# A change to a kernel

A Trainium2 kernel in Tile for eight cores. Each change is traced through the code before it is run; then its result is given, and at the end why.

## The reference

~~~python
import numpy as np
import jax
import jax.numpy as jnp
def _softmax(x, axis=-1):
    return jax.nn.softmax(x, axis=axis)
def _gelu(x):
    return jax.nn.gelu(x, approximate=True)
def _silu(x):
    return jax.nn.silu(x)
def _sigmoid(x):
    return jax.nn.sigmoid(x)
def _layernorm(x, axis=-1, eps=1e-05):
    m = jnp.mean(x, axis=axis, keepdims=True)
    v = jnp.var(x, axis=axis, keepdims=True)
    return (x - m) / jnp.sqrt(v + eps)
def _scatter_add(tgt, idx, src, axis=0):
    return tgt.at[idx].add(src)
def _segment_sum(src, seg, n):
    return jax.ops.segment_sum(src, seg, n)
kernel_name = 'mk_macaron_d1_jaxref_r8_aeec90'
def setup_float32(seed: int=0):
    np.random.seed(seed)
    _w = jnp.asarray
    def _L0_attn_setup():
        import jax, jax.numpy as jnp
        import numpy as np
        B, L, D, P = (4, 512, 128, 32)
        EPS = 1e-08
        def _feature_map(x):
            return jax.nn.elu(x) + 1.0
        key = jax.random.key(0)
        kx, kq, kk, kv, kp = jax.random.split(key, 5)
        x = jax.random.normal(kx, (B, L, D), dtype=jnp.float32)
        scale = 1.0 / np.sqrt(D)
        Wq = jax.random.uniform(kq, (D, D), jnp.float32, -scale, scale)
        Wk = jax.random.uniform(kk, (D, D), jnp.float32, -scale, scale)
        Wv = jax.random.uniform(kv, (D, D), jnp.float32, -scale, scale)
        g = jax.random.normal(kp, (D, P), dtype=jnp.float32)
        proj, _ = jnp.linalg.qr(g, mode='reduced')
        return {'x': x, 'Wq': Wq, 'Wk': Wk, 'Wv': Wv, 'proj': proj}
    _L0_attn_in = _L0_attn_setup()
    def _L0_ffn_setup():
        import jax, jax.numpy as jnp
        import numpy as np
        D_MODEL = 128
        D_FF = 512
        N_EXPERTS = 4
        key = jax.random.key(0)
        ks = jax.random.split(key, 8)
        s_in = 1.0 / np.sqrt(D_MODEL)
        s_ff = 1.0 / np.sqrt(D_FF)
        x = jax.random.normal(ks[0], (4, 256, D_MODEL), dtype=jnp.float32)
        W1 = jax.random.uniform(ks[1], (N_EXPERTS, D_MODEL, D_FF), jnp.float32, -s_in, s_in)
        b1 = jax.random.uniform(ks[2], (N_EXPERTS, D_FF), jnp.float32, -s_in, s_in)
        W2 = jax.random.uniform(ks[3], (N_EXPERTS, D_FF, D_MODEL), jnp.float32, -s_ff, s_ff)
        b2 = jax.random.uniform(ks[4], (N_EXPERTS, D_MODEL), jnp.float32, -s_ff, s_ff)
        Wg = jax.random.uniform(ks[5], (D_MODEL, N_EXPERTS), jnp.float32, -s_in, s_in)
        bg = jax.random.uniform(ks[6], (N_EXPERTS,), jnp.float32, -s_in, s_in)
        return {'x': x, 'W1': W1, 'b1': b1, 'W2': W2, 'b2': b2, 'Wg': Wg, 'bg': bg}
    _L0_ffn_in = _L0_ffn_setup()
    _d = {'L0_attn_x': _L0_attn_in['x'], 'L0_attn_Wq': _L0_attn_in['Wq'], 'L0_attn_Wk': _L0_attn_in['Wk'], 'L0_attn_Wv': _L0_attn_in['Wv'], 'L0_attn_proj': _L0_attn_in['proj'], 'L0_ffn_W1': _L0_ffn_in['W1'], 'L0_ffn_b1': _L0_ffn_in['b1'], 'L0_ffn_W2': _L0_ffn_in['W2'], 'L0_ffn_b2': _L0_ffn_in['b2'], 'L0_ffn_Wg': _L0_ffn_in['Wg'], 'L0_ffn_bg': _L0_ffn_in['bg']}
    _x0 = _d['L0_attn_x']
    _d['L0_attn_x'] = jax.random.normal(jax.random.fold_in(jax.random.key(0), 1), (2, 2048, 128), dtype=_x0.dtype)
    del _x0
    return _d
def reference_float32(L0_attn_x, L0_attn_Wq, L0_attn_Wk, L0_attn_Wv, L0_attn_proj, L0_ffn_W1, L0_ffn_b1, L0_ffn_W2, L0_ffn_b2, L0_ffn_Wg, L0_ffn_bg):
    def _L0_attn_ref(x, Wq, Wk, Wv, proj):
        import jax, jax.numpy as jnp
        import numpy as np
        B, L, D, P = (4, 512, 128, 32)
        EPS = 1e-08
        def _feature_map(x):
            return jax.nn.elu(x) + 1.0
        q = jnp.einsum('bld,ed->ble', x, Wq)
        k = jnp.einsum('bld,ed->ble', x, Wk)
        v = jnp.einsum('bld,ed->ble', x, Wv)
        q_prime = _feature_map(q @ proj)
        k_prime = _feature_map(k @ proj)
        kv = jnp.einsum('blp,bld->bpd', k_prime, v)
        num = jnp.einsum('blp,bpd->bld', q_prime, kv)
        z = 1.0 / (jnp.sum(q_prime, axis=-1, keepdims=True) + EPS)
        return num * z
    def _L0_ffn_ref(x, W1, b1, W2, b2, Wg, bg):
        import jax, jax.numpy as jnp
        import numpy as np
        D_MODEL = 128
        D_FF = 512
        N_EXPERTS = 4
        gate_logits = jnp.einsum('bld,de->ble', x, Wg) + bg
        idx = jnp.argmax(jax.nn.softmax(gate_logits, axis=-1), axis=-1)
        h = jnp.einsum('bld,edf->belf', x, W1) + b1[None, :, None, :]
        h = jax.nn.gelu(h, approximate=False)
        y = jnp.einsum('belf,efd->beld', h, W2) + b2[None, :, None, :]
        onehot = jax.nn.one_hot(idx, N_EXPERTS, dtype=x.dtype)
        out = jnp.einsum('beld,ble->bld', y, onehot)
        return out
    x = L0_attn_x
    x = x + 0.5 * _L0_ffn_ref(_layernorm(x, axis=-1), L0_ffn_W1, L0_ffn_b1, L0_ffn_W2, L0_ffn_b2, L0_ffn_Wg, L0_ffn_bg)
    x = x + _L0_attn_ref(_layernorm(x, axis=-1), L0_attn_Wq, L0_attn_Wk, L0_attn_Wv, L0_attn_proj)
    x = x + 0.5 * _L0_ffn_ref(_layernorm(x, axis=-1), L0_ffn_W1, L0_ffn_b1, L0_ffn_W2, L0_ffn_b2, L0_ffn_Wg, L0_ffn_bg)
    return x
_drawn_inputs = setup_float32
def setup_float32(seed=0):
    import zlib
    import numpy as np
    out = dict(_drawn_inputs(seed))
    spreads = {}
    factors = {}
    for name, (base, spread) in spreads.items():
        noise = np.random.default_rng([zlib.crc32(name.encode()), seed]).standard_normal(out[name].shape)
        drawn = base * np.exp(spread * noise) if base else spread * noise
        out[name] = jnp.asarray(drawn.astype(out[name].dtype))
    for name, factor in factors.items():
        out[name] = (out[name] * factor).astype(out[name].dtype)
    return out
def setup_inputs():
    return {k: jnp.asarray(v).astype(jnp.bfloat16) for k, v in setup_float32(0).items()}
def reference(**inputs):
    out = reference_float32(**{k: v.astype(jnp.float32) for k, v in inputs.items()})
    return jax.tree.map(lambda v: v.astype(jnp.bfloat16), out)
~~~

## The kernel

This version passes the check below.

~~~python
import numpy as np
import ml_dtypes
from concourse import bass, mybir
BF = mybir.dt.bfloat16
F32 = mybir.dt.float32
ALU = mybir.AluOpType
ACT = mybir.ActivationFunctionType
AX = mybir.AxisListType
PS = bass.MemoryType.PSUM
def input_shard_spec():
    return {"L0_attn_x": (None, ("core_a", "core_b", "hbm"), None)}
def _tables():
    ident = np.eye(128, dtype=np.float32)
    cen = np.eye(128, dtype=np.float32)
    cen[127, :] = -1.0
    cen[:, 127] = 0.0
    return np.concatenate([ident, cen], axis=1).astype(ml_dtypes.bfloat16)
def kernel(tc, ins, outs):
    nc = tc.nc
    out = outs[0]
    V, S, G, T = nc.vector, nc.scalar, nc.gpsimd, nc.tensor
    groups = [list(range(8))]
    with (
        tc.tile_pool(name="const", bufs=1) as cp,
        tc.tile_pool(name="work", bufs=2) as wp,
        tc.tile_pool(name="ps_y", bufs=1, space=PS) as py,
    ):
        ybank = [py.tile([128, 512], F32, name=f"ybank{i}") for i in range(2)]
        mbank = [py.tile([128, 512], F32, name=f"mbank{i}") for i in range(2)]
        hb = [py.tile([128, 1024], F32, name=f"hb{i}") for i in range(2)]
        ctr = {"y": 0, "m": 0, "h": 0, "c": 0}
        def hslot(n):
            ctr["h"] += 1
            return hb[ctr["h"] % 2][:, 0:n]
        def cslot():
            ctr["c"] += 1
            return (hb[0], hb[1], mbank[0], mbank[1])[ctr["c"] % 4][:, 0:512]
        def pmt(dt=F32):
            h = mbank[ctr["m"] % 2]
            ctr["m"] += 1
            return h[:] if dt == F32 else h[:].bitcast(BF)
        def yt():
            ctr["y"] += 1
            return ybank[ctr["y"] % 2][:, 0:256].rearrange("p (c d) -> p c d", c=2)
        tab_d = nc.inline_tensor(_tables(), name="tables")
        xin = cp.tile([128, 2, 2, 128], BF, name="xin")
        nc.sync.dma_start(out=xin[:, 0], in_=ins["L0_attn_x"][0].rearrange("(p c) d -> p c d", c=2))
        tab = cp.tile([128, 256], BF, name="tab")
        nc.sync.dma_start(out=tab[:], in_=tab_d[:, :])
        ident, cen = tab[:, 0:128], tab[:, 128:256]
        w1 = [cp.tile([128, 2, 512], BF, name=f"w1_{i}") for i in range(2)]
        w1p = cp.tile([128, 4, 512], BF, name="w1p")
        nc.sync.dma_start(out=w1[0][:], in_=ins["L0_ffn_W1"][0:2].rearrange("e d f -> d e f"))
        nc.sync.dma_start(out=w1[1][:], in_=ins["L0_ffn_W1"][2:4].rearrange("e d f -> d e f"))
        wsrc = cp.tile([128, 512], BF, name="wsrc")
        V.memset(wsrc[:], 0.0)
        actw = cp.tile([128, 8], F32, name="actw")
        S.activation(actw[:], wsrc[:, 0:8], ACT.Gelu)
        wgh = cp.tile([128, 2, 4], BF, name="wgh")
        V.memset(wgh[:], 0.0)
        xnT = [cp.tile([128, 256], BF, name=f"xnT{i}") for i in range(2)]
        for i in range(2):
            V.memset(xnT[i][:], 1.0)
        row0 = cp.tile([128, 128], BF, name="row0")
        V.memset(row0[:], 0.0)
        V.memset(row0[0:1], 1.0)
        b2r = cp.tile([128, 4, 128], BF, name="b2r")
        V.memset(b2r[:], 0.0)
        G.dma_start(out=xin[:, 1], in_=ins["L0_attn_x"][1].rearrange("(c p) d -> p c d", c=2))
        G.dma_start(out=w1p[127:128], in_=ins["L0_ffn_b1"][:, :].unsqueeze(0))
        wg = cp.tile([128, 4], BF, name="wg")
        nc.sync.dma_start(out=wg[:], in_=ins["L0_ffn_Wg"][:, :])
        nc.sync.dma_start(out=wgh[127:128, 0, :], in_=ins["L0_ffn_bg"][:].unsqueeze(0))
        w2 = [cp.tile([128, 2, 4, 128], BF, name=f"w2_{i}") for i in range(2)]
        nc.sync.dma_start(out=w2[0][:], in_=ins["L0_ffn_W2"][0:2].rearrange("e (p c) d -> p e c d", c=4))
        nc.sync.dma_start(out=b2r[0:1], in_=ins["L0_ffn_b2"][:, :].unsqueeze(0))
        nc.sync.dma_start(out=w2[1][:], in_=ins["L0_ffn_W2"][2:4].rearrange("e (p c) d -> p e c d", c=4))
        proj = cp.tile([128, 32], BF, name="proj")
        nc.sync.dma_start(out=proj[:], in_=ins["L0_attn_proj"][:, :])
        wqkv = cp.tile([128, 3, 128], BF, name="wqkv")
        for i, nm in enumerate(("Wk", "Wq", "Wv")):
            nc.sync.dma_start(out=wqkv[:, i], in_=ins["L0_attn_" + nm][:, :])
        mhalf = cp.tile([128, 2], F32, name="mhalf")
        G.memset(mhalf[:], -0.5)
        kfp = [cp.tile([128, 2, 128], BF, name=f"kfp{i}") for i in range(2)]
        for i in range(2):
            V.memset(kfp[i][:], 0.0)
        def warm(n, cols=512):
            p = hslot(512)
            for _ in range(n):
                T.matmul(p[:, 0:cols], lhsT=wsrc[:, 0:128], rhs=wsrc[:, 0:cols], start=True, stop=True)
        def stats1(x):
            st = wp.tile([128, 2, 6], F32, name="st")
            for c in range(2):
                V.bn_stats(st[:, c], x[:, c])
            return st
        def stats2(st):
            mv = wp.tile([128, 2, 2], F32, name="mv")
            for c in range(2):
                V.bn_aggr(mv[:, c], st[:, c])
            ve = wp.tile([128, 2], F32, name="ve")
            G.tensor_scalar(ve[:], mv[:, :, 1], 1e-5, None, ALU.add)
            rs = wp.tile([128, 2], F32, name="rs")
            G.tensor_tensor(rs[:], ve[:], mhalf[:], ALU.pow)
            return mv, rs
        def stats(x):
            return stats2(stats1(x))
        def apply(x, mv, rs):
            xn = wp.tile([128, 2, 128], BF, name="xn")
            for c in range(2):
                V.tensor_scalar(xn[:, c], x[:, c], mv[:, c, 0:1], rs[:, c : c + 1], ALU.subtract, ALU.mult)
            return xn
        def transposed(xn):
            pt = pmt(BF)
            for c in range(2):
                T.transpose(pt[:, c * 128 : (c + 1) * 128], xn[:, c], ident)
            return pt[:, 0:256]
        def evac_xnT(b, pt):
            V.tensor_copy(xnT[b][0:127], pt[0:127])
        gs = {}
        def W1(b, e, defer=False):
            hp = hslot(1024)
            for fc in range(4):
                T.matmul(hp[:, fc * 256 : (fc + 1) * 256], lhsT=w1p[:, e, fc::4], rhs=xnT[b][:], start=True, stop=True)
            g = wp.tile([128, 4, 256], BF, name=f"g{e}")
            def act():
                S.activation(g[:].rearrange("p a b -> p (a b)"), hp, ACT.Gelu)
            gs[b, e] = g
            if defer:
                return act
            act()
        def gate(b):
            xT = xnT[b]
            lg = pmt()
            for c in range(2):
                for k in range(2):
                    T.matmul(lg[:, c * 4 : c * 4 + 4], lhsT=xT[:, c * 128 : (c + 1) * 128], rhs=wgh[:, k], start=(k == 0), stop=(k == 1))
            lv = lg[:, 0:8].rearrange("p (c e) -> p c e", c=2)
            mx = wp.tile([128, 2], F32, name="mx")
            V.tensor_reduce(mx[:], lv, AX.X, ALU.max)
            m1 = wp.tile([128, 2, 4], F32, name="m1")
            V.tensor_tensor(m1[:], lv, mx[:].unsqueeze(2).broadcast_to([128, 2, 4]), ALU.is_ge)
            n = wp.tile([128, 2, 2], F32, name="n")
            G.tensor_scalar(n[:], m1[:, :, 1:3], -1.0, 1.0, ALU.mult, ALU.add)
            P = wp.tile([128, 2, 4], F32, name="P")
            G.memset(P[:, :, 0:1], 0.5)
            G.tensor_scalar(P[:, :, 1:2], m1[:, :, 0:1], -0.5, 0.5, ALU.mult, ALU.add)
            G.tensor_tensor(P[:, :, 2:3], P[:, :, 1:2], n[:, :, 0:1], ALU.mult)
            G.tensor_tensor(P[:, :, 3:4], P[:, :, 2:3], n[:, :, 1:2], ALU.mult)
            m = wp.tile([128, 2, 4], F32, name="m")
            G.tensor_tensor(m[:], m1[:], P[:], ALU.mult)
            return m
        def W2(b, e):
            yp = yt()
            g = gs[b, e]
            T.matmul(yp, lhsT=row0[:], rhs=b2r[:, e].unsqueeze(1).broadcast_to([128, 2, 128]), start=True, stop=False, skip_group_check=True)
            for c in range(2):
                for fc in range(4):
                    T.matmul(
                        yp[:, c],
                        lhsT=g[:, fc, c * 128 : (c + 1) * 128],
                        rhs=w2[e // 2][:, e % 2, fc],
                        start=False,
                        stop=(c == 1 and fc == 3),
                        skip_group_check=True,
                    )
            return yp
        def comb1(yp, e, m, acc, y, c):
            V.scalar_tensor_tensor(y[:, c], yp[:, c], m[:, c, e : e + 1], acc[:, c], ALU.mult, ALU.add)
        def comb(yp, e, m, acc, y):
            for c in range(2):
                comb1(yp, e, m, acc, y, c)
        def subm(x, mv, act):
            xc = wp.tile([128, 2, 128], BF, name="xc")
            for c in range(2):
                if act:
                    S.activation(xc[:, c], x[:, c], ACT.Identity, bias=mv[:, c, 0:1], scale=-1.0)
                else:
                    V.tensor_scalar(xc[:, c], x[:, c], mv[:, c, 0:1], -1.0, ALU.subtract, ALU.mult)
            return xc
        def qkv(pt, act):
            xT = wp.tile([128, 256], BF, name="xTa")
            if act:
                S.copy(xT[:], pt)
            else:
                V.tensor_copy(xT[:], pt)
            pp = pmt()
            kq = pp[:, 0:128].rearrange("p (s c k) -> p s c k", s=2, c=2)
            for c in range(2):
                T.matmul(kq[:, :, c, :], lhsT=xT[:, c * 128 : (c + 1) * 128], rhs=wall[:, 0:64].rearrange("p (s k) -> p s k", s=2), start=True, stop=True)
            vp = pmt()
            for c in range(2):
                T.matmul(vp[:, c * 128 : 128 + c * 128], lhsT=xT[:, c * 128 : (c + 1) * 128], rhs=wall[:, 64:192], start=True, stop=True)
            return pp, vp
        def feat_h(pp, rs, pool):
            hs = wp.tile([128, 2, 2, 32], F32, name="hs")
            V.tensor_tensor(
                hs[:],
                pp[:, 0:128].rearrange("p (s c k) -> p s c k", s=2, c=2),
                rs[:].unsqueeze(1).unsqueeze(3).broadcast_to([128, 2, 2, 32]),
                ALU.mult,
            )
            hf = hs[:].rearrange("p s c k -> p (s c k)")
            t = wp.tile([128, 128], F32, name="t")
            S.activation(t[:], hf, ACT.Tanh, scale=-0.5)
            rl = wp.tile([128, 2, 64], F32, name="rl")
            (G if pool else V).tensor_scalar(rl[:].rearrange("p s k -> p (s k)"), hf, 0.0, -1.0, ALU.max, ALU.add)
            return t, rl
        def feat_e(t):
            V.tensor_scalar(t[:], t[:], 0.0, 1.0, ALU.max, ALU.add)
            ek = wp.tile([128, 2, 64], F32, name="ek")
            V.reciprocal(ek[:, 0], t[:, 0:64])
            return ek
        def feat_x(ek, t):
            V.reciprocal(ek[:, 1], t[:, 64:128])
        def feat_k(b, ek, rl):
            V.scalar_tensor_tensor(
                kfp[b][:, :, 0:32],
                ek[:, 0].rearrange("p (c k) -> p c k", c=2), 2.0,
                rl[:, 0].rearrange("p (c k) -> p c k", c=2), ALU.mult, ALU.add,
            )
        def vals(vp, rs, act):
            v = wp.tile([128, 2, 128], BF, name="v")
            if act:
                for c in range(2):
                    S.mul(v[:, c], vp[:, c * 128 : 128 + c * 128], rs[:, c : c + 1])
            else:
                V.tensor_tensor(
                    v[:],
                    vp[:, 0:256].rearrange("p (c d) -> p c d", c=2),
                    rs[:].unsqueeze(2).broadcast_to([128, 2, 128]),
                    ALU.mult,
                )
            return v
        def kvmm(b, v):
            kv = pmt()
            for c in range(2):
                T.matmul(kv[:, 0:128], lhsT=kfp[b][:, c], rhs=v[:, c], start=(c == 0), stop=(c == 1))
            return kv
        def kvsend(b, kv, act):
            kvs = wp.tile([32, 128], BF, name="kvs")
            if act:
                S.copy(kvs[:], kv[0:32, 0:128])
            else:
                V.tensor_copy(kvs[:], kv[0:32, 0:128])
            inc = cc.remote_dma_broadcast_einops(every[b][:], kvs[:], remote_sem=cc.sems[b], repeat="R (h p) f -> S (R p) h f", sizes={"h": 2})
            cc.wait_inc(cc.sems[b], inc, acquire=[every[b][:]])
        def qfeat(ek, rl):
            qf = wp.tile([128, 4, 16], BF, name="qf")
            V.scalar_tensor_tensor(qf[:].rearrange("p a k -> p (a k)"), ek[:, 1], 2.0, rl[:, 1], ALU.mult, ALU.add)
            return qf
        def qrep(qf):
            qr = wp.tile([128, 4, 8, 16], BF, name="qr")
            V.tensor_copy(qr[:], qf[:].unsqueeze(2).broadcast_to([128, 4, 8, 16]))
            return qr
        def zsum(qf):
            z = wp.tile([128, 2], F32, name="z")
            V.tensor_reduce(z[:], qf[:].rearrange("p (c h) k -> p c (h k)", c=2), AX.X, ALU.add)
            return z
        def zeps(z):
            V.tensor_scalar(z[:], z[:], 1e-8, None, ALU.add)
        def zrec(z):
            V.reciprocal(z[:], z[:])
        def qtrans(qz, act):
            qT = wp.tile([128, 4, 128], BF, name="qT")
            pt = pmt(BF)
            for c in range(2):
                for h in range(2):
                    i = 2 * c + h
                    T.transpose(
                        pt[:, i * 128 : i * 128 + 128],
                        qz[:, i].rearrange("p r k -> p (r k)"),
                        ident,
                    )
            if act:
                S.copy(qT[:].rearrange("p a b -> p (a b)"), pt[:, 0:512])
            else:
                V.tensor_copy(qT[:].rearrange("p a b -> p (a b)"), pt[:, 0:512])
            return qT
        def attn_num(b, qT):
            nm = pmt()
            for c in range(2):
                for h in range(2):
                    T.matmul(nm[:, c * 128 : c * 128 + 128], lhsT=qT[:, 2 * c + h], rhs=every[b][:, h], start=(h == 0), stop=(h == 1))
            return nm[:, 0:256]
        def attn_add(nm, z, x, y, c):
            V.scalar_tensor_tensor(y[:, c], nm[:, c * 128 : (c + 1) * 128], z[:, c : c + 1], x[:, c], ALU.mult, ALU.add)
        def send_out(b):
            inc = cc.remote_dma_broadcast_einops(gat[:], x3[b][:].rearrange("p c d -> p (c d)"), remote_sem=cc.sems[2], repeat="R p f -> S p R f")
            cc.wait_inc(cc.sems[2], inc, acquire=[gat[:]])
            nc.sync.dma_start(out=out[b].rearrange("(r p c) d -> p r (c d)", r=8, c=2), in_=gat[:])
        def send_chunk(c):
            inc = cc.remote_dma_broadcast_einops(gac[c][:], x3[1][:, c], remote_sem=cc.sems[3 + c], repeat="R (p two) f -> S p R (two f)", sizes={"two": 2})
            cc.wait_inc(cc.sems[3 + c], inc, acquire=[gac[c][:]])
            nc.sync.dma_start(out=out[1].rearrange("(r c q two) d -> c q r (two d)", r=8, c=2, two=2)[c], in_=gac[c][:])
        def stats_c(x, c):
            st = wp.tile([128, 6], F32, name="stc")
            V.bn_stats(st[:], x[:, c])
            mv = wp.tile([128, 2], F32, name="mvc")
            V.bn_aggr(mv[:], st[:])
            ve = wp.tile([128, 1], F32, name="vec")
            G.tensor_scalar(ve[:], mv[:, 1:2], 1e-5, None, ALU.add)
            rs = wp.tile([128, 1], F32, name="rsc")
            G.tensor_tensor(rs[:], ve[:], mhalf[:, 0:1], ALU.pow)
            return mv, rs
        def apply_c(x, c, mv, rs):
            xn = wp.tile([128, 128], BF, name="xnc")
            V.tensor_scalar(xn[:], x[:, c], mv[:, 0:1], rs[:], ALU.subtract, ALU.mult)
            return xn
        def trans_c(xn, c):
            pt = pmt(BF)[:, 0:128]
            T.transpose(pt, xn[:], ident)
            return pt
        def evac_c(pt, c):
            V.tensor_copy(xnT[1][0:127, c * 128 : (c + 1) * 128], pt[0:127])
        def gate_c(c):
            lg = pmt()
            for k in range(2):
                T.matmul(lg[:, 0:4], lhsT=xnT[1][:, c * 128 : (c + 1) * 128], rhs=wgh[:, k], start=(k == 0), stop=(k == 1))
            mx = wp.tile([128, 1], F32, name="mxc")
            V.tensor_reduce(mx[:], lg[:, 0:4], AX.X, ALU.max)
            m1 = wp.tile([128, 4], F32, name="m1c")
            V.tensor_tensor(m1[:], lg[:, 0:4], mx[:].broadcast_to([128, 4]), ALU.is_ge)
            n = wp.tile([128, 2], F32, name="nc")
            G.tensor_scalar(n[:], m1[:, 1:3], -1.0, 1.0, ALU.mult, ALU.add)
            P = wp.tile([128, 4], F32, name="Pc")
            G.memset(P[:, 0:1], 0.5)
            G.tensor_scalar(P[:, 1:2], m1[:, 0:1], -0.5, 0.5, ALU.mult, ALU.add)
            G.tensor_tensor(P[:, 2:3], P[:, 1:2], n[:, 0:1], ALU.mult)
            G.tensor_tensor(P[:, 3:4], P[:, 2:3], n[:, 1:2], ALU.mult)
            m = wp.tile([128, 4], F32, name="mc")
            G.tensor_tensor(m[:], m1[:], P[:], ALU.mult)
            return m
        def W1c(e, c):
            hp = cslot()
            for fc in range(4):
                T.matmul(hp[:, fc * 128 : (fc + 1) * 128], lhsT=w1p[:, e, fc::4], rhs=xnT[1][:, c * 128 : (c + 1) * 128], start=True, stop=True)
            g = wp.tile([128, 4, 128], BF, name=f"gc{e}")
            S.activation(g[:].rearrange("p a b -> p (a b)"), hp, ACT.Gelu)
            gs[1, e, c] = g
        def W2c(e, c):
            ctr["y"] += 1
            yp = ybank[ctr["y"] % 2][:, 0:128]
            T.matmul(yp, lhsT=row0[:], rhs=b2r[:, e], start=True, stop=False)
            for fc in range(4):
                T.matmul(yp, lhsT=gs[1, e, c][:, fc], rhs=w2[e // 2][:, e % 2, fc], start=False, stop=(fc == 3))
            return yp
        def combc(yp, e, m, c, y):
            V.scalar_tensor_tensor(y[:, c], yp, m[:, e : e + 1], x2[1][:, c], ALU.mult, ALU.add)
        x1 = [cp.tile([128, 2, 128], F32, name=f"x1_{b}") for b in range(2)]
        x2 = [cp.tile([128, 2, 128], F32, name=f"x2_{b}") for b in range(2)]
        x3 = [cp.tile([128, 2, 128], BF, name=f"x3_{b}") for b in range(2)]
        every = [cp.tile([128, 2, 128], BF, name=f"every{b}") for b in range(2)]
        gat = cp.tile([128, 8, 256], BF, name="gat")
        gac = [cp.tile([64, 8, 256], BF, name=f"gac{c}") for c in range(2)]
        wall = cp.tile([128, 192], BF, name="wall")
        def center(e, pw):
            T.matmul(pw, lhsT=cen, rhs=w1[e // 2][:, e % 2], start=True, stop=True)
        def fill(n):
            warm(n)
        def body():
            warm(6)
            mv0, rs0 = stats(xin[:, 0])
            for e in range(2):
                pw = hslot(512)
                center(e, pw)
                S.copy(w1p[0:127, e], pw[0:127])
            xn0 = apply(xin[:, 0], mv0, rs0)
            pt0 = transposed(xn0)
            center(2, ybank[0][:])
            S.copy(w1p[0:127, 2], ybank[0][0:127])
            pg = pmt()
            T.matmul(pg[:, 0:4], lhsT=cen, rhs=wg[:], start=True, stop=True)
            evac_xnT(0, pt0)
            W1(0, 0)
            V.tensor_copy(wgh[0:127, 0], pg[0:127, 0:4])
            V.tensor_tensor(wgh[0:127, 1], pg[0:127, 0:4], wgh[0:127, 0], ALU.subtract)
            W1(0, 1)
            mv1, rs1 = stats(xin[:, 1])
            center(3, ybank[1][:])
            V.tensor_copy(w1p[0:127, 3], ybank[1][0:127])
            m0 = gate(0)
            W1(0, 2)
            y0 = W2(0, 0)
            xn1 = apply(xin[:, 1], mv1, rs1)
            pt1 = transposed(xn1)
            W1(0, 3)
            evac_xnT(1, pt1)
            pq = pmt()
            for i in range(2):
                T.matmul(pq[:, i * 32 : i * 32 + 32], lhsT=wqkv[:, i], rhs=proj[:], start=True, stop=True)
            comb(y0, 0, m0, xin[:, 0], x1[0])
            y1 = W2(0, 1)
            m1 = gate(1)
            V.tensor_scalar(wall[:, 0:64], pq[:, 0:64], -1.0, None, ALU.mult)
            W1(1, 0)
            comb(y1, 1, m0, x1[0], x1[0])
            y2 = W2(0, 2)
            pv = pmt(BF)
            T.transpose(pv[:, 0:128], wqkv[:, 2], ident)
            V.tensor_scalar(wall[:, 64:192], pv[:, 0:128], -1.0, None, ALU.mult)
            comb(y2, 2, m0, x1[0], x1[0])
            y3 = W2(0, 3)
            W1(1, 1)
            comb(y3, 3, m0, x1[0], x1[0])
            mv, rsA = stats(x1[0])
            xc = subm(x1[0], mv, False)
            y0 = W2(1, 0)
            W1(1, 2)
            pt = transposed(xc)
            comb1(y0, 0, m1, xin[:, 1], x1[1], 0)
            y1 = W2(1, 1)
            pp, vp = qkv(pt, False)
            g13 = W1(1, 3, True)
            comb1(y0, 0, m1, xin[:, 1], x1[1], 1)
            hA = feat_h(pp, rsA, True)
            g13()
            v = vals(vp, rsA, False)
            comb1(y1, 1, m1, x1[1], x1[1], 0)
            ek = feat_e(hA[0])
            rl = hA[1]
            y2 = W2(1, 2)
            feat_k(0, ek, rl)
            kv = kvmm(0, v)
            comb1(y1, 1, m1, x1[1], x1[1], 1)
            feat_x(ek, hA[0])
            kvsend(0, kv, True)
            y3 = W2(1, 3)
            qf = qfeat(ek, rl)
            qr = qrep(qf)
            comb(y2, 2, m1, x1[1], x1[1])
            qT0 = qtrans(qr, True)
            z0 = zsum(qf)
            comb(y3, 3, m1, x1[1], x1[1])
            zeps(z0)
            st1 = stats1(x1[1])
            zrec(z0)
            fill(3)
            mv, rsB = stats2(st1)
            xc = subm(x1[1], mv, True)
            nm = attn_num(0, qT0)
            attn_add(nm, z0, x1[0], x2[0], 0)
            attn_add(nm, z0, x1[0], x2[0], 1)
            pt = transposed(xc)
            stC = stats1(x2[0])
            mvC, rsC = stats2(stC)
            fill(2)
            pp, vp = qkv(pt, True)
            hB = feat_h(pp, rsB, True)
            v = vals(vp, rsB, True)
            fill(3)
            ek = feat_e(hB[0])
            rl = hB[1]
            feat_k(1, ek, rl)
            kv = kvmm(1, v)
            xn = apply(x2[0], mvC, rsC)
            pt = transposed(xn)
            kvsend(1, kv, True)
            evac_xnT(0, pt)
            W1(0, 0)
            m0 = gate(0)
            feat_x(ek, hB[0])
            qf = qfeat(ek, rl)
            qr = qrep(qf)
            W1(0, 1)
            qT1 = qtrans(qr, False)
            z1 = zsum(qf)
            zeps(z1)
            zrec(z1)
            y = W2(0, 0)
            nm = attn_num(1, qT1)
            W1(0, 2)
            attn_add(nm, z1, x1[1], x2[1], 0)
            mva, rsa = stats_c(x2[1], 0)
            attn_add(nm, z1, x1[1], x2[1], 1)
            mvb, rsb = stats_c(x2[1], 1)
            comb(y, 0, m0, x2[0], x2[0])
            y = W2(0, 1)
            xn = apply_c(x2[1], 0, mva, rsa)
            W1(0, 3)
            pta = trans_c(xn, 0)
            evac_c(pta, 0)
            comb(y, 1, m0, x2[0], x2[0])
            xn = apply_c(x2[1], 1, mvb, rsb)
            y = W2(0, 2)
            ptb = trans_c(xn, 1)
            evac_c(ptb, 1)
            W1c(0, 0)
            comb(y, 2, m0, x2[0], x2[0])
            ma = gate_c(0)
            W1c(1, 0)
            mb = gate_c(1)
            y = W2(0, 3)
            comb(y, 3, m0, x2[0], x3[0])
            send_out(0)
            W1c(2, 0)
            seq = [(0, 0), (1, 0), (2, 0), (3, 0), (0, 1), (1, 1), (2, 1), (3, 1)]
            for i, (e, c) in enumerate(seq):
                if i + 3 < len(seq):
                    W1c(*seq[i + 3])
                yp = W2c(e, c)
                combc(yp, e, (ma, mb)[c], c, x3[1] if e == 3 else x2[1])
                if (e, c) == (3, 0):
                    send_chunk(0)
            send_chunk(1)
        E = mybir.EngineType
        shared = [t[:] for t in (*every, gat, *gac)]
        with (
            tc.manual_schedule(engines={E.PE, E.DVE, E.Activation, E.Pool}),
            tc.collective(replica_groups=groups, shared_outs=shared, sems=5) as cc,
        ):
            body()
~~~

## The check

Each version is built for the chip and then run in the instruction-level simulator with its race detector on. The run must end, and the outputs must be finite and agree with the reference within bounds. A version can fail by a data race, a semaphore race, a deadlock, NaN or inf, wrong values, a read of memory that it has not written, or a refusal by the build. The simulator fills memory that was never written with NaN and refuses most reads of bytes that still belong to an earlier tile. Tile gives a tile its slot at its first write; tiles of one tag take their slots in the order in which the code first writes them, while other ready work may be reordered; a deadlock over slots is found when the kernel is built.

## Change 1, to the kernel above

~~~diff
--- before.py
+++ after.py
@@ -45,6 +45,7 @@
         tab_d = nc.inline_tensor(_tables(), name="tables")
         xin = cp.tile([128, 2, 2, 128], BF, name="xin")
         nc.sync.dma_start(out=xin[:, 0], in_=ins["L0_attn_x"][0].rearrange("(p c) d -> p c d", c=2))
+        nc.sync.dma_start(out=xin[:, 1], in_=ins["L0_attn_x"][1].rearrange("(c p) d -> p c d", c=2))
         tab = cp.tile([128, 256], BF, name="tab")
         nc.sync.dma_start(out=tab[:], in_=tab_d[:, :])
         ident, cen = tab[:, 0:128], tab[:, 128:256]
@@ -66,7 +67,6 @@
         V.memset(row0[0:1], 1.0)
         b2r = cp.tile([128, 4, 128], BF, name="b2r")
         V.memset(b2r[:], 0.0)
-        G.dma_start(out=xin[:, 1], in_=ins["L0_attn_x"][1].rearrange("(c p) d -> p c d", c=2))
         G.dma_start(out=w1p[127:128], in_=ins["L0_ffn_b1"][:, :].unsqueeze(0))
         wg = cp.tile([128, 4], BF, name="wg")
         nc.sync.dma_start(out=wg[:], in_=ins["L0_ffn_Wg"][:, :])
@@ -74,6 +74,8 @@
         w2 = [cp.tile([128, 2, 4, 128], BF, name=f"w2_{i}") for i in range(2)]
         nc.sync.dma_start(out=w2[0][:], in_=ins["L0_ffn_W2"][0:2].rearrange("e (p c) d -> p e c d", c=4))
         nc.sync.dma_start(out=b2r[0:1], in_=ins["L0_ffn_b2"][:, :].unsqueeze(0))
+        b2c = cp.tile([4, 128], BF, name="b2c")
+        nc.sync.dma_start(out=b2c[:], in_=ins["L0_ffn_b2"][:, :])
         nc.sync.dma_start(out=w2[1][:], in_=ins["L0_ffn_W2"][2:4].rearrange("e (p c) d -> p e c d", c=4))
         proj = cp.tile([128, 32], BF, name="proj")
         nc.sync.dma_start(out=proj[:], in_=ins["L0_attn_proj"][:, :])
@@ -82,6 +84,11 @@
             nc.sync.dma_start(out=wqkv[:, i], in_=ins["L0_attn_" + nm][:, :])
         mhalf = cp.tile([128, 2], F32, name="mhalf")
         G.memset(mhalf[:], -0.5)
+        Pt = cp.tile([128, 4, 4], F32, name="Pt")
+        G.memset(Pt[:, 0:2, 0:1], 0.5)
+        G.memset(Pt[:, 2:4, 0:1], 1.0)
+        xm = [cp.tile([128, 2, 256], BF, name=f"xm{i}") for i in range(2)]
+        mT = cp.tile([4, 256], BF, name="mT")
         kfp = [cp.tile([128, 2, 128], BF, name=f"kfp{i}") for i in range(2)]
         for i in range(2):
             V.memset(kfp[i][:], 0.0)
@@ -118,10 +125,10 @@
         def evac_xnT(b, pt):
             V.tensor_copy(xnT[b][0:127], pt[0:127])
         gs = {}
-        def W1(b, e, defer=False):
+        def W1(b, e, defer=False, src=None):
             hp = hslot(1024)
             for fc in range(4):
-                T.matmul(hp[:, fc * 256 : (fc + 1) * 256], lhsT=w1p[:, e, fc::4], rhs=xnT[b][:], start=True, stop=True)
+                T.matmul(hp[:, fc * 256 : (fc + 1) * 256], lhsT=w1p[:, e, fc::4], rhs=xnT[b][:] if src is None else src, start=True, stop=True)
             g = wp.tile([128, 4, 256], BF, name=f"g{e}")
             def act():
                 S.activation(g[:].rearrange("p a b -> p (a b)"), hp, ACT.Gelu)
@@ -150,6 +157,54 @@
             m = wp.tile([128, 2, 4], F32, name="m")
             G.tensor_tensor(m[:], m1[:], P[:], ALU.mult)
             return m
+        def gate01():
+            lg = pmt()
+            for i in range(4):
+                for k in range(2):
+                    T.matmul(lg[:, i * 4 : i * 4 + 4], lhsT=xnT[i // 2][:, (i % 2) * 128 : (i % 2 + 1) * 128], rhs=wgh[:, k], start=(k == 0), stop=(k == 1))
+            lv = lg[:, 0:16].rearrange("p (c e) -> p c e", c=4)
+            mx = wp.tile([128, 4], F32, name="mx4")
+            V.tensor_reduce(mx[:], lv, AX.X, ALU.max)
+            m1 = wp.tile([128, 4, 4], F32, name="m14")
+            V.tensor_tensor(m1[:], lv, mx[:].unsqueeze(2).broadcast_to([128, 4, 4]), ALU.is_ge)
+            n = wp.tile([128, 4, 3], F32, name="n4")
+            G.tensor_scalar(n[:], m1[:, :, 0:3], -1.0, 1.0, ALU.mult, ALU.add)
+            for e in range(3):
+                G.tensor_tensor(Pt[:, :, e + 1 : e + 2], Pt[:, :, e : e + 1], n[:, :, e : e + 1], ALU.mult)
+            m = wp.tile([128, 2, 4], F32, name="m")
+            G.tensor_tensor(m[:], m1[:, 0:2], Pt[:, 0:2], ALU.mult)
+            mb = wp.tile([128, 2, 4], BF, name="mb")
+            G.tensor_tensor(mb[:], m1[:, 2:4], Pt[:, 2:4], ALU.mult)
+            return m, mb
+        def maskrep(mb, i):
+            mr = pmt()
+            for e in range(2):
+                for c in range(2):
+                    o = e * 256 + c * 128
+                    T.matmul(mr[:, o : o + 128], lhsT=mb[:, c, 2 * i + e : 2 * i + e + 1].broadcast_to([128, 128]), rhs=ident, start=True, stop=True)
+            return mr
+        def xmask(mr, i):
+            V.tensor_tensor(xm[i][:], mr.rearrange("p (e t) -> p e t", e=2), xnT[1][:].unsqueeze(1).broadcast_to([128, 2, 256]), ALU.mult)
+        def maskT(mb):
+            pt = pmt()
+            for c in range(2):
+                T.matmul(pt[0:4, c * 128 : c * 128 + 128], lhsT=mb[:, c, :], rhs=ident, start=True, stop=True)
+            return pt
+        def bias_m(yp):
+            for c in range(2):
+                T.matmul(yp[:, c], lhsT=mT[:, c * 128 : (c + 1) * 128], rhs=b2c[:], start=(c == 0), stop=False, skip_group_check=True)
+        def W2m(yp, e):
+            g = gs[1, e]
+            for c in range(2):
+                for fc in range(4):
+                    T.matmul(
+                        yp[:, c],
+                        lhsT=g[:, fc, c * 128 : (c + 1) * 128],
+                        rhs=w2[e // 2][:, e % 2, fc],
+                        start=False,
+                        stop=(e == 3 and fc == 3),
+                        skip_group_check=True,
+                    )
         def W2(b, e):
             yp = yt()
             g = gs[b, e]
@@ -192,7 +247,7 @@
             for c in range(2):
                 T.matmul(vp[:, c * 128 : 128 + c * 128], lhsT=xT[:, c * 128 : (c + 1) * 128], rhs=wall[:, 64:192], start=True, stop=True)
             return pp, vp
-        def feat_h(pp, rs, pool):
+        def feat_h(pp, rs, ex):
             hs = wp.tile([128, 2, 2, 32], F32, name="hs")
             V.tensor_tensor(
                 hs[:],
@@ -201,10 +256,15 @@
                 ALU.mult,
             )
             hf = hs[:].rearrange("p s c k -> p (s c k)")
+            rl = wp.tile([128, 2, 64], F32, name="rl")
+            if ex:
+                ek = wp.tile([128, 2, 64], F32, name="ek")
+                S.activation(ek[:].rearrange("p s k -> p (s k)"), hf, ACT.Exp)
+                G.tensor_scalar(rl[:].rearrange("p s k -> p (s k)"), hf, 0.0, None, ALU.max)
+                return ek, rl
             t = wp.tile([128, 128], F32, name="t")
             S.activation(t[:], hf, ACT.Tanh, scale=-0.5)
-            rl = wp.tile([128, 2, 64], F32, name="rl")
-            (G if pool else V).tensor_scalar(rl[:].rearrange("p s k -> p (s k)"), hf, 0.0, -1.0, ALU.max, ALU.add)
+            G.tensor_scalar(rl[:].rearrange("p s k -> p (s k)"), hf, 0.0, -1.0, ALU.max, ALU.add)
             return t, rl
         def feat_e(t):
             V.tensor_scalar(t[:], t[:], 0.0, 1.0, ALU.max, ALU.add)
@@ -216,8 +276,8 @@
         def feat_k(b, ek, rl):
             V.scalar_tensor_tensor(
                 kfp[b][:, :, 0:32],
-                ek[:, 0].rearrange("p (c k) -> p c k", c=2), 2.0,
-                rl[:, 0].rearrange("p (c k) -> p c k", c=2), ALU.mult, ALU.add,
+                ek[:, 0].rearrange("p (c k) -> p c k", c=2), 1.0 if b else 2.0,
+                rl[:, 0].rearrange("p (c k) -> p c k", c=2), ALU.min if b else ALU.mult, ALU.add,
             )
         def vals(vp, rs, act):
             v = wp.tile([128, 2, 128], BF, name="v")
@@ -245,9 +305,9 @@
                 V.tensor_copy(kvs[:], kv[0:32, 0:128])
             inc = cc.remote_dma_broadcast_einops(every[b][:], kvs[:], remote_sem=cc.sems[b], repeat="R (h p) f -> S (R p) h f", sizes={"h": 2})
             cc.wait_inc(cc.sems[b], inc, acquire=[every[b][:]])
-        def qfeat(ek, rl):
+        def qfeat(b, ek, rl):
             qf = wp.tile([128, 4, 16], BF, name="qf")
-            V.scalar_tensor_tensor(qf[:].rearrange("p a k -> p (a k)"), ek[:, 1], 2.0, rl[:, 1], ALU.mult, ALU.add)
+            V.scalar_tensor_tensor(qf[:].rearrange("p a k -> p (a k)"), ek[:, 1], 1.0 if b else 2.0, rl[:, 1], ALU.min if b else ALU.mult, ALU.add)
             return qf
         def qrep(qf):
             qr = wp.tile([128, 4, 8, 16], BF, name="qr")
@@ -347,6 +407,8 @@
             return yp
         def combc(yp, e, m, c, y):
             V.scalar_tensor_tensor(y[:, c], yp, m[:, e : e + 1], x2[1][:, c], ALU.mult, ALU.add)
+        def preload(fn):
+            S.activation(actw[:], wsrc[:, 0:8], fn)
         x1 = [cp.tile([128, 2, 128], F32, name=f"x1_{b}") for b in range(2)]
         x2 = [cp.tile([128, 2, 128], F32, name=f"x2_{b}") for b in range(2)]
         x3 = [cp.tile([128, 2, 128], BF, name=f"x3_{b}") for b in range(2)]
@@ -359,114 +421,120 @@
         def fill(n):
             warm(n)
         def body():
-            warm(6)
+            warm(7)
             mv0, rs0 = stats(xin[:, 0])
-            for e in range(2):
-                pw = hslot(512)
-                center(e, pw)
-                S.copy(w1p[0:127, e], pw[0:127])
+            mv1, rs1 = stats(xin[:, 1])
+            pw = hslot(512)
+            center(0, pw)
+            S.copy(w1p[0:127, 0], pw[0:127])
             xn0 = apply(xin[:, 0], mv0, rs0)
             pt0 = transposed(xn0)
+            evac_xnT(0, pt0)
+            pw = hslot(512)
+            center(1, pw)
+            S.copy(w1p[0:127, 1], pw[0:127])
             center(2, ybank[0][:])
             S.copy(w1p[0:127, 2], ybank[0][0:127])
             pg = pmt()
             T.matmul(pg[:, 0:4], lhsT=cen, rhs=wg[:], start=True, stop=True)
-            evac_xnT(0, pt0)
             W1(0, 0)
             V.tensor_copy(wgh[0:127, 0], pg[0:127, 0:4])
             V.tensor_tensor(wgh[0:127, 1], pg[0:127, 0:4], wgh[0:127, 0], ALU.subtract)
+            xn1 = apply(xin[:, 1], mv1, rs1)
             W1(0, 1)
-            mv1, rs1 = stats(xin[:, 1])
+            pt1 = transposed(xn1)
+            evac_xnT(1, pt1)
             center(3, ybank[1][:])
+            m0, mb = gate01()
             V.tensor_copy(w1p[0:127, 3], ybank[1][0:127])
-            m0 = gate(0)
             W1(0, 2)
             y0 = W2(0, 0)
-            xn1 = apply(xin[:, 1], mv1, rs1)
-            pt1 = transposed(xn1)
             W1(0, 3)
-            evac_xnT(1, pt1)
             pq = pmt()
             for i in range(2):
                 T.matmul(pq[:, i * 32 : i * 32 + 32], lhsT=wqkv[:, i], rhs=proj[:], start=True, stop=True)
+            V.tensor_scalar(wall[:, 0:64], pq[:, 0:64], -1.0, None, ALU.mult)
             comb(y0, 0, m0, xin[:, 0], x1[0])
+            mr = maskrep(mb, 0)
+            xmask(mr, 0)
             y1 = W2(0, 1)
-            m1 = gate(1)
-            V.tensor_scalar(wall[:, 0:64], pq[:, 0:64], -1.0, None, ALU.mult)
-            W1(1, 0)
+            mr = maskrep(mb, 1)
             comb(y1, 1, m0, x1[0], x1[0])
+            W1(1, 0, src=xm[0][:, 0])
             y2 = W2(0, 2)
+            xmask(mr, 1)
+            pm = maskT(mb)
+            comb(y2, 2, m0, x1[0], x1[0])
+            y3 = W2(0, 3)
+            V.tensor_copy(mT[:], pm[0:4, 0:256])
+            W1(1, 1, src=xm[0][:, 1])
+            comb(y3, 3, m0, x1[0], x1[0])
+            mv, rsA = stats(x1[0])
             pv = pmt(BF)
             T.transpose(pv[:, 0:128], wqkv[:, 2], ident)
+            xc = subm(x1[0], mv, False)
             V.tensor_scalar(wall[:, 64:192], pv[:, 0:128], -1.0, None, ALU.mult)
-            comb(y2, 2, m0, x1[0], x1[0])
-            y3 = W2(0, 3)
-            W1(1, 1)
-            comb(y3, 3, m0, x1[0], x1[0])
-            mv, rsA = stats(x1[0])
-            xc = subm(x1[0], mv, False)
-            y0 = W2(1, 0)
-            W1(1, 2)
+            yb = yt()
+            bias_m(yb)
+            W2m(yb, 0)
+            W1(1, 2, src=xm[1][:, 0])
             pt = transposed(xc)
-            comb1(y0, 0, m1, xin[:, 1], x1[1], 0)
-            y1 = W2(1, 1)
+            W2m(yb, 1)
             pp, vp = qkv(pt, False)
-            g13 = W1(1, 3, True)
-            comb1(y0, 0, m1, xin[:, 1], x1[1], 1)
-            hA = feat_h(pp, rsA, True)
+            g13 = W1(1, 3, True, src=xm[1][:, 1])
+            hA = feat_h(pp, rsA, False)
             g13()
             v = vals(vp, rsA, False)
-            comb1(y1, 1, m1, x1[1], x1[1], 0)
             ek = feat_e(hA[0])
             rl = hA[1]
-            y2 = W2(1, 2)
+            W2m(yb, 2)
             feat_k(0, ek, rl)
+            feat_x(ek, hA[0])
             kv = kvmm(0, v)
-            comb1(y1, 1, m1, x1[1], x1[1], 1)
-            feat_x(ek, hA[0])
             kvsend(0, kv, True)
-            y3 = W2(1, 3)
-            qf = qfeat(ek, rl)
+            preload(ACT.Exp)
+            W2m(yb, 3)
+            qf = qfeat(0, ek, rl)
+            for c in range(2):
+                V.scalar_tensor_tensor(x1[1][:, c], yb[:, c], 0.5, xin[:, 1, c], ALU.mult, ALU.add)
             qr = qrep(qf)
-            comb(y2, 2, m1, x1[1], x1[1])
+            st1 = stats1(x1[1])
             qT0 = qtrans(qr, True)
+            mv, rsB = stats2(st1)
+            xc = subm(x1[1], mv, True)
             z0 = zsum(qf)
-            comb(y3, 3, m1, x1[1], x1[1])
             zeps(z0)
-            st1 = stats1(x1[1])
             zrec(z0)
             fill(3)
-            mv, rsB = stats2(st1)
-            xc = subm(x1[1], mv, True)
+            pt = transposed(xc)
+            fill(1)
+            pp, vp = qkv(pt, True)
+            hB = feat_h(pp, rsB, True)
             nm = attn_num(0, qT0)
             attn_add(nm, z0, x1[0], x2[0], 0)
             attn_add(nm, z0, x1[0], x2[0], 1)
-            pt = transposed(xc)
+            v = vals(vp, rsB, True)
+            preload(ACT.Gelu)
+            fill(2)
+            ek, rl = hB
+            feat_k(1, ek, rl)
             stC = stats1(x2[0])
             mvC, rsC = stats2(stC)
+            kv = kvmm(1, v)
+            kvsend(1, kv, True)
+            qf = qfeat(1, ek, rl)
+            qr = qrep(qf)
             fill(2)
-            pp, vp = qkv(pt, True)
-            hB = feat_h(pp, rsB, True)
-            v = vals(vp, rsB, True)
-            fill(3)
-            ek = feat_e(hB[0])
-            rl = hB[1]
-            feat_k(1, ek, rl)
-            kv = kvmm(1, v)
             xn = apply(x2[0], mvC, rsC)
+            qT1 = qtrans(qr, True)
             pt = transposed(xn)
-            kvsend(1, kv, True)
             evac_xnT(0, pt)
             W1(0, 0)
             m0 = gate(0)
-            feat_x(ek, hB[0])
-            qf = qfeat(ek, rl)
-            qr = qrep(qf)
-            W1(0, 1)
-            qT1 = qtrans(qr, False)
             z1 = zsum(qf)
             zeps(z1)
             zrec(z1)
+            W1(0, 1)
             y = W2(0, 0)
             nm = attn_num(1, qT1)
             W1(0, 2)
~~~

### Trace

1. The diff in order.
 - `xin[:, 1]` moves from the `G` queue to the `sync` queue.
 - New `b2c` [4,128], loaded by DMA.
 - New `Pt` [128,4,4] F32 with two memsets, `xm` two tiles of [128,2,256], `mT` [4,256].
 - `W1` gains `src`.
 - New `gate01`, `maskrep`, `xmask`, `maskT` (all on mbank or SBUF), `bias_m` and `W2m` (ybank).
 - `feat_h` takes `ex`; `feat_k` and `qfeat` branch on `b`.
 - `preload` writes `actw`.
 - The body is reordered: `warm(7)`, batch 1 of the first FFN by masked inputs, `kvsend(1)` and `attn_num(0)` moved.

2. Loads. Are the bytes written before the first read? `xin[:, 1]` has one writer, its DMA, ahead of `stats(xin[:, 1])`. `b2c` is filled whole on partitions 0 to 3 from a [4,128] source. `Pt` columns 0 are memset: 0.5 for rows 0:2, 1.0 for rows 2:4. `xm` and `mT` get their writers in the body. Growth is about 3 KiB per partition; no sum is needed.

3. `gate01`. The matmuls run i = 0..3, k = 0,1 into columns 4i..4i+3 of one bank. Does a later `start` spoil an earlier group? Group i ends at k=1 before group i+1 starts, and by the Trainium skill's PSUM page a start clears bits and keeps data, so finished columns survive. Both xnT tiles are evacuated earlier, and `wgh` rows 0:127 are written before `xn1`. Then `n` = 1-m1 for experts 0..2, and Pt[e+1] = Pt[e]*n[e], with column 0 from the memset. Column 3 is written at e=2 before the product with m1. The result is a first-match one-hot: 0.5 for batch 0, 1 for batch 1. All Pool operands are SBUF.

4. `maskrep`. lhsT is `mb[:, c, j:j+1]` broadcast to [128,128], rhs is `ident`; out[m,t] = mask[t]. For i=0, offsets are 0,128,256,384, and the last ends at 512, one bank. Is a zero-step stationary operand legal? The skill's TensorE page gives the FWL column step range as -1023 to 1024, which holds 0, and no printed rule refuses it. `xmask` reads PSUM once and SBUF once, giving xm[i][p,e,t] = mask*xnT[1]. Row 127 of xnT is 1.0, so row 127 of xm is the mask, and the `b1` row of `w1p` is masked with the rest. Unselected tokens get h = 0 and gelu(0) = 0.

5. `maskT` and `bias_m`. `maskT` gives mb transposed on partitions 0 to 3, columns 0:256, copied to all of `mT`. `bias_m` has c=0 with start=True on columns 0:128, then c=1 with start=False on columns 128:256. Does c=1 add onto stale data? The c=0 start clears the bits of the whole bank in all four quadrants it writes (M=128), so c=1 finds clear bits and overwrites. `W2m` then adds for e=0..3, with no start. Contraction lengths match: 4 partitions in `mT` and in `b2c`, both starting at 0. The K=4 and K=128 matmuls share row group 0, and matmuls complete in program order.

6. Does another matmul start in the bank of `yb` while it is open? `ctr["y"]`: y0 takes 1 (ybank1), y1 2 (ybank0), y2 3 (ybank1), y3 4 (ybank0), yb 5 (ybank1). The next `W2(0, 0)` takes 6, ybank0, after the combination reads `yb`. `center(3, ybank[1])` is copied before y0. `comb(y2…)` stands before yb. The open accumulation is undisturbed.

7. mbank by call: pt0 M0, pg M1, pt1 M0, gate01 M1, pq M0, maskrep0 M1, maskrep1 M0, maskT M1, pv M0, transposed M1, pp M0, vp M1, kv M0, qtrans M1, transposed M0, pp M1, vp M0, nm M1, kv M1 or M0? Counting on: nm is the 18th, M1; kv is the 19th, M0. vp, the 17th, is M0, and `vals` has read it before `kvmm(1, v)`. Then qtrans M1, transposed M0, gate M1, nm M0.
 Tight places: pg is read by the `wgh` writes before gate01; maskrep1 by `xmask(mr, 1)` before pv; pm by the `mT` copy before the transposed M1; pv by the `wall` write before pp; pp of batch 1 by `hs` before nm; kv by `kvsend` before its bank returns. Each holds.

8. hb: every `hslot` that is read is consumed at once except `g13`. Between it and its activation stands `feat_h`, which takes no slot. The tail's parity shifts may alter which bank `trans_c` or `gate_c` uses, but each of those is consumed before the next `W1c`, and the `nm` reads precede `trans_c`.

9. Slots with two buffers, under a fixed order per engine. `st`, `mv`, `rs`: the `mv` and `rs` of sets 0 and 1 are both live until the two applies; the third comes at `stats(x1[0])` afterwards. rsC comes after `vals(vp, rsB, True)`, and rsA is last read by the first `vals`. `rl`, `ek`, `hs`, `v`, `qf`, `qr`, `z`: two uses each. `g0` third use follows `W2m(yb, 0)`. `m` has two uses. No first write waits on a later reader, so no slot cycle appears.

10. Features for batch 1: exp(h), then min with 1.0, plus max(h,0), equals elu+1. `ek` is written whole, both halves, so no `feat_x` is needed. Batch 0 keeps tanh: 2/(1+max(t,0)) + max(h,0) - 1; `feat_x` now stands before `qfeat(0…)`. The callers' arguments agree with the new signatures.

11. `preload` rewrites `actw` on the same engine with a defined input (`wsrc` is zero); nobody reads it. By the skill's ScalarE page the back end places table loads ahead of an activation that needs one, so Gelu and Exp stay right.

12. Collectives: the order remains kvsend(0), kvsend(1), send_out, chunks, each with its own semaphore, and each send stands before its wait. `attn_num(0)` now follows the batch-1 projections, later than its acquire. `attn_num(1)` still follows `kvsend(1)`. Every core runs the same order, so no wait cycle forms.

13. Result of batch 1: 0.5*(gelu sum + selected b2) + x equals the reference; masks are exact in bf16. `m1` is gone from the body and has no remaining body reader.

14. No fault stands. The riskiest access is the start=False write of columns 128:256 in `bias_m`, closed by `start=(c == 0)` in the same bank; next is the broadcast stationary operand. The forecast is a pass.

Verdict before the run: it passes the check (chance of passing: 85 in 100).

### Result

The version passed the check.

## Why change 1 passed

A near version gave wrong values:

~~~text
AssertionError: relative error 7.199943e-02 > 2e-2
assert 0.07199943469878262 < 0.02
~~~

From that version to this one:

~~~diff
--- before.py
+++ after.py
@@ -193,5 +193,5 @@
         def bias_m(yp):
             for c in range(2):
-                T.matmul(yp[:, c], lhsT=mT[:, c * 128 : (c + 1) * 128], rhs=b2c[:], start=True, stop=False, skip_group_check=True)
+                T.matmul(yp[:, c], lhsT=mT[:, c * 128 : (c + 1) * 128], rhs=b2c[:], start=(c == 0), stop=False, skip_group_check=True)
         def W2m(yp, e):
             g = gs[1, e]
@@ -422,5 +422,5 @@
             warm(n)
         def body():
-            warm(6)
+            warm(7)
             mv0, rs0 = stats(xin[:, 0])
             mv1, rs1 = stats(xin[:, 1])
~~~

`bias_m` is where this change could most easily break. It opens one accumulation over both halves of a 256-column tile in a single PSUM bank, and `W2m` then adds with `start=False`. The rule comes from the Trainium skill's PSUM page: a matmul with the first flag clears the written-bits of the whole 2 KiB bank on the quadrants it writes and leaves the data; a later matmul without the flag overwrites where the bit is clear.

With `start=(c == 0)`, the c=0 matmul clears the bank and sets the bits of columns 0:128. The c=1 matmul finds clear bits, overwrites columns 128:256 and sets their bits. All `W2m` matmuls then add.

The near version had `start=True` for both. Its c=1 matmul cleared the bits of columns 0:128, so the first matmul of `W2m(yb, 0)` on `yp[:, 0]`, at fc=0, overwrote the selected `b2` there, while later ones added. Half of batch 1 lost its bias in the first FFN: finite but wrong, as `relative error 7.199943e-02 > 2e-2` reports. The message names no tile, but only two lines differ: `warm(7)` adds one matmul of zeros into an `hb` bank that nothing reads before it is rewritten, so the differing `start` is the only line that can change a value.

The trace in hindsight. The forecast was right. Step 5 decided it: it asked whether c=1 adds onto stale data and closed that with the bank-wide clear by c=0; the near version issues that clear a second time, at c=1, after columns 0:128 are written. Step 6 supports it: recounted, `yb` is the fifth `yt()` call, so ybank1, and the next call gets ybank0. Step 7's bank count also holds, with `nm` 18th and `kv` 19th.

Step 4 left the zero-step stationary operand on the absence of a printed refusal; the build and simulator accepted it, and no chip run is shown. The passing check agrees with the slot and collective conclusions of steps 9 and 12 as well.

To carry over. When a change accumulates into several column ranges of one PSUM bank on the same quadrants and later matmuls add to all of them, check that only the first matmul issued there carries `start=True`; a second one clears the written-bits of the finished range, and the next add overwrites it.
